# A change to a kernel

A Trainium2 kernel in Tile. Each change is traced through the code before it is run; then its result is given, and at the end why.

## The inputs

From the reference program:

~~~python
kernel_name = 'mk_adj_preln_d2_adj_256_6af9d3'
~~~

The reference program's inputs, by name, type and shape:

~~~text
x: float32 [128, 128, 256]
adj: float32 [128, 128, 128]
L0_gnn_weight: float32 [256, 256]
L0_gnn_bias: float32 [256]
L1_gnn_fc_w: float32 [256, 2048]
L1_gnn_fc_b: float32 [2048]
L1_gnn_q_w: float32 [256, 1]
L1_gnn_q_b: float32 [1]
L1_gnn_k_w: float32 [256, 1]
L1_gnn_k_b: float32 [1]
L1_gnn_fp_w: float32 [2048, 256]
L1_gnn_fp_b: float32 [256]
~~~

## The kernel

This version passes the check below. Lines that stand in the diff are not repeated here, as marked.

~~~python
from contextlib import ExitStack
import concourse.bass as bass
import concourse.tile as tile
from concourse import mybir
from concourse.bass import ts
# ... lines 6 to 11 stand in the diff
PSUM = bass.MemoryType.PSUM
P = 128
D = 256
NC = D // P
# ... lines 16 to 368 stand in the diff
~~~

## The check

Each version is built for the chip and then run in the instruction-level simulator with its race detector on. The run must end, and the outputs must be finite and agree with the reference within bounds. A version can fail by a data race, a semaphore race, a deadlock, NaN or inf, wrong values, a read of memory that it has not written, or a refusal by the build. The simulator fills memory that was never written with NaN and refuses most reads of bytes that still belong to an earlier tile. Tile gives a tile its slot at its first write; tiles of one tag take their slots in the order in which the code first writes them, while other ready work may be reordered; a deadlock over slots is found when the kernel is built. The race detector takes semaphore waits and drains, with what follows from them, as order. Queue order serves between TensorE's matmuls and transposes, except in the row-tile case below; on another engine it does not order a compute instruction's write after an earlier compute instruction's read, whatever the distance. It also counts as data races, when nothing orders them, two engines on one PSUM bank and 32-partition quadrant, reads included; two matmuls from different row tiles of one tiling mode into one bank and quadrant; and two Pool instructions in which different Q7 cores both read or both write the same 16 partitions, the cores being counted from each operand's start partition. A wait on an engine's compute instruction covers its earlier compute instructions. Most reads of SBUF or PSUM bytes last written under another tensor's name are refused, padding included.

## Change 1, to the kernel above

~~~diff
--- before.py
+++ after.py
@@ -6,6 +6,10 @@
 from concourse.masks import make_identity
 from concourse._compat import with_exitstack
 FP = mybir.dt.float32
+FPR = mybir.dt.float32r
+HP = mybir.dt.float16
+BF = mybir.dt.bfloat16
+I32 = mybir.dt.int32
 AF = mybir.ActivationFunctionType
 ALU = mybir.AluOpType
 AX = mybir.AxisListType
@@ -16,353 +20,633 @@
 H = 8
 HD = H * D
 GB = 4
-Q = 32
 NEG = -1000000000.0
 EPS = 1e-5
+W2 = 2 * (D + D + 2)
+PARTS = 3
+QK = 2 * H
+RG = QK * PARTS
+KR = 2 * RG
+H2_S = 2.0**11
+W_S = 2.0**13
+V_S = 2.0**-18
+AT_S = 2.0**15
+PERIOD = 9.6
+STEP = 0.001
+def _at(iteration, time):
+    return iteration * PERIOD + time
+GRAPH = {
+    "logits": _at(-2, 4.55),
+    "masked_0": _at(-2, 5.2),
+    "masked_1": _at(-2, 6.0),
+    "lowest": _at(-2, 7.0),
+    "leaky_0": _at(-2, 7.5),
+    "leaky_1": _at(-2, 8.8),
+    "exp_0": _at(-2, 8.2),
+    "exp_1": _at(-2, 8.6),
+    "exp_2": _at(-2, 9.0),
+    "exp_3": _at(-1, 0.0),
+    "exp_4": _at(-1, 0.4),
+    "exp_5": _at(-1, 0.8),
+    "exp_6": _at(-1, 1.9),
+    "exp_7": _at(-1, 2.3),
+    "inverse": _at(-1, 2.7),
+    "normalised": _at(-1, 3.0),
+    "a_hi": _at(-1, 4.9),
+    "a_lo": _at(-1, 5.9),
+    "a_turn": _at(-1, 8.3),
+    "v_0": _at(0, 0.0),
+    "v_hi_0": _at(0, 1.35),
+    "v_lo_0": _at(0, 1.9),
+    "v_1": _at(0, 1.3),
+    "v_hi_1": _at(0, 2.65),
+    "v_lo_1": _at(0, 3.2),
+    "v_2": _at(0, 5.0),
+    "v_hi_2": _at(0, 6.35),
+    "v_lo_2": _at(0, 6.9),
+    "v_3": _at(0, 6.3),
+    "v_hi_3": _at(0, 7.65),
+    "v_lo_3": _at(0, 8.2),
+    "attend_0": _at(1, 2.6),
+    "attend_1": _at(1, 7.6),
+    "z": _at(1, 9.1),
+}
+GROUP = {
+    "load_x": _at(-14, 0),
+    "load_adj": _at(-14, 0.1),
+    "stats0_01": _at(-13, 4.2),
+    "stats0_23": _at(-12, 4.2),
+    "norm0": _at(-12, 8.4),
+    "shift0": _at(-11, 0.1),
+    "relu0_01": _at(-11, 4.8),
+    "relu0_23": _at(-11, 6.9),
+    "bias": _at(-11, 8.4),
+    "ah_0": _at(-10, 3.9),
+    "ah_hi_0": _at(-10, 4.9),
+    "ah_lo_0": _at(-10, 5.4),
+    "ah_1": _at(-10, 8.9),
+    "ah_hi_1": _at(-9, 1.8),
+    "ah_lo_1": _at(-9, 2.3),
+    "layer0_0": _at(-8, 3.9),
+    "x1_0": _at(-8, 5.1),
+    "layer0_1": _at(-7, 3.9),
+    "x1_1": _at(-7, 5.1),
+    "mask": _at(-8, 8.4),
+    "stats1_01": _at(-7, 4.2),
+    "stats1_23": _at(-6, 4.2),
+    "norm1": _at(-6, 8.4),
+    "shift1": _at(-5, 0.1),
+    "relu1_01": _at(-5, 4.8),
+    "relu1_23": _at(-5, 6.9),
+    "h2_hi": _at(-4, 4.8),
+    "h2_lo": _at(-4, 5.8),
+    "h2_turn": _at(-4, 7.1),
+    "qk": _at(-3, 2.6),
+    "qk_sum": _at(-3, 3.8),
+    "qk_parts": _at(-3, 3.9),
+    "parts_turn": _at(-3, 8.9),
+    "sides": _at(-2, 1.6),
+    "spread_0": _at(-2, 1.7),
+    "spread_1": _at(-2, 5.9),
+    "bias1": _at(0, 8.4),
+    "squash": _at(6, 5.0),
+    "finish": _at(6, 8.4),
+}
+SETUP = _at(-4, 4.0)
 @with_exitstack
 def gnn_then_gat_kernel(
     ctx: ExitStack,
     tc: tile.TileContext,
     x: bass.AP,
     adj: bass.AP,
-    w0: bass.AP,
-    b0: bass.AP,
-    fc_w: bass.AP,
-    fc_b: bass.AP,
-    q_w: bass.AP,
-    q_b: bass.AP,
-    k_w: bass.AP,
-    k_b: bass.AP,
-    fp_w: bass.AP,
-    fp_b: bass.AP,
+    heads_w: bass.AP,
+    cols: bass.AP,
+    rows: bass.AP,
     out: bass.AP,
 ):
     nc = tc.nc
-    NG = x.shape[0] // GB
+    NG = x.shape[0]
+    NI = NG * GB
+    NK = HD // P
     const = ctx.enter_context(tc.tile_pool(name="const", bufs=1))
-    io = ctx.enter_context(tc.tile_pool(name="io", bufs=2))
+    gp = ctx.enter_context(tc.tile_pool(name="group", bufs=2))
+    at = ctx.enter_context(tc.tile_pool(name="graph", bufs=2))
+    small = ctx.enter_context(tc.tile_pool(name="small", bufs=3))
+    ps = ctx.enter_context(tc.tile_pool(name="ps", bufs=1, space=PSUM))
+    ctx.enter_context(tc.manual_schedule())
     ident = const.tile([P, P], FP, name="ident")
-    make_identity(nc, ident)
-    eps = const.tile([P, 1], FP, name="eps")
-    nc.vector.memset(eps, EPS)
-    w0_sb = const.tile([P, NC, D], FP, name="w0_sb")
-    nc.sync.dma_start(w0_sb, w0.rearrange("(c p) o -> p c o", p=P))
+    identb = const.tile([P, P], BF, name="identb")
+    mhalf = const.tile([P, GB], FP, name="mhalf")
+    cols_sb = const.tile([P, NC * D + NK], FP, name="cols")
     b0_bc = const.tile([P, D], FP, name="b0_bc")
-    nc.sync.dma_start(b0_bc, b0.partition_broadcast(P))
-    fpb_bc = const.tile([P, D], FP, name="fpb_bc")
-    nc.sync.dma_start(fpb_bc, fp_b.partition_broadcast(P))
-    wm = const.tile([P, NC, HD], FP, name="wm")
-    bm = const.tile([P, HD], FP, name="bm")
-    wqk = const.tile([P, NC, Q], FP, name="wqk")
-    nc.vector.memset(wqk, 0.0)
+    row = const.tile([1, D + 2], FP, name="row")
+    ones = const.tile([1, P], FP, name="ones")
+    w0h = const.tile([P, NC, D], FPR, name="w0h")
+    w0l = const.tile([P, NC, D], FPR, name="w0l")
+    wmh = const.tile([P, NC, HD], HP, name="wmh")
+    wml = const.tile([P, NC, HD], HP, name="wml")
+    wqh = const.tile([P, NC, QK], HP, name="wqh")
+    wql = const.tile([P, NC, QK], HP, name="wql")
+    cvec = const.tile([P, D], FP, name="cvec")
+    bqk = const.tile([P, QK], FP, name="bqk")
+    unscale_o = const.tile([P, 1], FP, name="unscale_o")
+    unscale_q = const.tile([P, 1], FP, name="unscale_q")
+    heads = const.tile([P, H], BF, name="heads")
     mq = const.tile([P, 1], FP, name="mq")
     mk = const.tile([P, 1], FP, name="mk")
-    lb = const.tile([P, 1], FP, name="lb")
-    rb = const.tile([P, 1], FP, name="rb")
-    heads = const.tile([P, H], FP, name="heads")
-    def load(g):
-        xg = io.tile([P, GB, D], FP, name="xg", tag="xg", bufs=3)
-        nc.sync.dma_start(xg, x[ts(g, GB)].rearrange("b n d -> n b d"))
-        ag = io.tile([P, GB, P], FP, name="ag", tag="ag", bufs=3)
-        nc.sync.dma_start(ag, adj[ts(g, GB)].rearrange("b n m -> n b m"))
-        return xg, ag
-    with tc.tile_pool(name="setup", bufs=1) as sp, tc.tile_pool(
-        name="setup_ps", bufs=2, space=PSUM
-    ) as spp:
-        NK = HD // P
-        fcw = sp.tile([P, NC, HD], FP, name="fcw")
-        nc.sync.dma_start(fcw, fc_w.rearrange("(c p) e -> p c e", p=P))
-        fpq = sp.tile([P, NK, D + 2], FP, name="fpq")
-        nc.sync.dma_start(fpq[:, :, 0:D], fp_w.rearrange("(k p) o -> p k o", p=P))
-        qk_col = sp.tile([P, NC, 2], FP, name="qk_col")
-        nc.sync.dma_start(qk_col[:, :, 0:1], q_w.rearrange("(c p) o -> p c o", p=P))
-        nc.sync.dma_start(qk_col[:, :, 1:2], k_w.rearrange("(c p) o -> p c o", p=P))
-        fcb = sp.tile([NK, P], FP, name="fcb")
-        nc.sync.dma_start(fcb, fc_b.rearrange("(k p) -> k p", p=P))
-        qkb = sp.tile([P, 2], FP, name="qkb")
-        nc.sync.dma_start(qkb[:, 0:1], q_b.partition_broadcast(P))
-        nc.sync.dma_start(qkb[:, 1:2], k_b.partition_broadcast(P))
-        for k in range(NK):
-            nc.gpsimd.tensor_copy(fpq[:, k, D : D + 2], qk_col[:, k % NC, :])
-        fcwT = sp.tile([P, NK, D], FP, name="fcwT")
-        for k2 in range(NK // 2):
-            tp = spp.tile([P, 2, NC, P], FP, name="tp", tag="tp")
-            for kk in range(2):
-                for c in range(NC):
-                    nc.tensor.transpose(tp[:, kk, c, :], fcw[:, c, ts(2 * k2 + kk, P)], ident)
-            nc.vector.tensor_copy(
-                fcwT[:, ts(k2, 2), :], tp.rearrange("p k c d -> p k (c d)")
-            )
+    mqg = const.tile([P, 2], FP, name="mqg")
+    mkg = const.tile([P, 2], FP, name="mkg")
+    def banks(name, tag, n=1, bufs=1, dtype=FP):
+        width = n * 2048 // mybir.dt.size(dtype)
+        return ps.tile([P, width], dtype, name=name, tag=tag, bufs=bufs)
+    def split_product(acc, pairs):
+        n = 3 * len(pairs)
+        i = 0
+        for (lh, ll), (rh, rl) in pairs:
+            for l, r in ((lh, rh), (lh, rl), (ll, rh)):
+                nc.tensor.matmul(acc, lhsT=l, rhs=r, start=(i == 0), stop=(i == n - 1))
+                i += 1
+    def row_constants():
+        make_identity(nc, ident)
+        nc.gpsimd.memset(mhalf, -0.5)
+        nc.gpsimd.memset(ones, 1.0)
+        nc.vector.tensor_copy(identb, ident)
+        sums = small.tile([P, H], FP, name="sums", tag="sums", bufs=1)
+        nc.vector.tensor_reduce(sums, ident.rearrange("p (g r) -> p r g", r=H), AX.X, ALU.add)
+        nc.vector.tensor_copy(heads, sums)
+        nc.vector.tensor_reduce(
+            mk, ident.rearrange("p (g t r) -> p t g r", t=2, r=H)[:, 1], AX.XY, ALU.add
+        )
+        nc.vector.tensor_scalar(mq, mk, -1.0, 1.0, ALU.mult, ALU.add)
+        half = small.tile([P, 2], FP, name="half", tag="half", bufs=1)
+        nc.vector.tensor_reduce(
+            half, ident[:, 0:KR].rearrange("p (t r) -> p t r", t=2), AX.X, ALU.add
+        )
+        nc.vector.tensor_scalar(mqg, half, mq, None, ALU.mult)
+        nc.vector.tensor_scalar(mkg, half, mk, None, ALU.mult)
+    def load_constants():
+        nc.sync.dma_start(cols_sb, cols)
+        nc.sync.dma_start(b0_bc, rows[0:D].partition_broadcast(P))
+        nc.sync.dma_start(row, rows[D : 2 * D + 2].unsqueeze(0))
+    def split_w0():
+        w0 = cols_sb[:, 0 : NC * D].rearrange("p (c o) -> p c o", c=NC)
+        nc.scalar.copy(w0h, w0)
+        nc.vector.tensor_tensor(w0l, w0, w0h.bitcast(FP), ALU.subtract)
+    fw = []
+    def load_weights():
+        for h in range(H):
+            tag, bufs = (("vh", 2), ("vl", 2), ("y", 3), ("a", 2))[h // 2]
+            t = at.tile([P, NC, W2 // NC], FP, name="fw", tag=tag, bufs=bufs)
+            nc.sync.dma_start(t, heads_w[h])
+            fw.append(t)
+    def prepare_weights():
+        wm = [
+            at.tile([P, 2, NC, D + 2], FP, name="wm", tag="aT", bufs=2)
+            if i < 2
+            else gp.tile([P, 2, NC, D + 2], FP, name="wm", tag="z", bufs=2)
+            for i in range(H // 2)
+        ]
+        gmh = small.tile([P, H * NC], FP, name="gmh", tag="gmh", bufs=1)
+        wq = const.tile([P, NC, QK], FP, name="wq")
         for h in range(H):
             for c in range(NC):
-                mp = spp.tile([P, D + 2], FP, name="mp", tag="mp")
+                mp = banks("mp", "v", bufs=3)[:, 0 : D + 2]
                 for kk in range(NC):
                     nc.tensor.matmul(
                         mp,
-                        lhsT=fcwT[:, NC * h + kk, ts(c, P)],
-                        rhs=fpq[:, NC * h + kk, :],
+                        lhsT=fw[h][:, kk, ts(c, P)],
+                        rhs=fw[h][:, kk, D : D + D + 2],
                         start=(kk == 0),
                         stop=(kk == NC - 1),
                     )
-                nc.scalar.copy(wm[:, c, ts(h, D)], mp[:, 0:D])
-                nc.vector.tensor_copy(wqk[:, c, h : h + 1], mp[:, D : D + 1])
-                nc.vector.tensor_copy(wqk[:, c, H + h : H + h + 1], mp[:, D + 1 : D + 2])
-        fcbT_ps = spp.tile([P, NK], FP, name="fcbT_ps", tag="tp")
-        nc.tensor.transpose(fcbT_ps, fcb, ident[0:NK, 0:NK])
-        fcbT = sp.tile([P, NK], FP, name="fcbT")
-        nc.vector.tensor_copy(fcbT, fcbT_ps)
-        fcb_bc = sp.tile([P, NK, P], FP, name="fcb_bc")
-        nc.vector.tensor_copy(fcb_bc, fcbT.unsqueeze(2).to_broadcast([P, NK, P]))
-        bqk = sp.tile([P, 2 * H], FP, name="bqk")
+                nc.scalar.copy(wm[h // 2][:, h % 2, c, :], mp)
+                i = NC * h + c
+                nc.vector.tensor_reduce(
+                    gmh[:, i : i + 1], mp[:, 0:D], AX.X, ALU.max, apply_absolute_value=True
+                )
+            nc.gpsimd.tensor_copy(
+                wq.rearrange("p c (t h) -> p c t h", t=2)[:, :, :, h],
+                wm[h // 2][:, h % 2, :, D : D + 2],
+            )
+        gm = small.tile([P, 2], FP, name="gm", tag="gm", bufs=1)
+        nc.vector.tensor_reduce(gm[:, 0:1], gmh, AX.X, ALU.max)
+        nc.vector.tensor_reduce(gm[:, 1:2], wq, AX.XY, ALU.max, apply_absolute_value=True)
+        gmb = small.tile([P, 2, P], FP, name="gmb", tag="gmb", bufs=1)
+        nc.vector.tensor_copy(gmb, gm.unsqueeze(2).to_broadcast([P, 2, P]))
+        gps = banks("gps", "p", bufs=2)[:, 0 : 2 * P].rearrange("p (t q) -> p t q", t=2)
+        for i in range(2):
+            nc.tensor.transpose(gps[:, i, :], gmb[:, i, :], ident)
+        top = small.tile([P, 2], FP, name="top", tag="top", bufs=1)
+        nc.vector.tensor_reduce(top, gps, AX.X, ALU.max)
+        nc.vector.tensor_scalar(top, top, 2.0**-100, 2.0**100, ALU.max, ALU.min)
+        nc.vector.tensor_scalar(
+            top.bitcast(I32), top.bitcast(I32), 0x7F800000, None, ALU.bitwise_and
+        )
+        scale = small.tile([P, 2], FP, name="scale", tag="scale", bufs=1)
+        nc.vector.reciprocal(scale, top)
+        nc.vector.tensor_scalar(scale, scale, W_S, None, ALU.mult)
+        nc.scalar.activation(wqh, wq, AF.Copy, scale=scale[:, 1:2])
+        nc.vector.scalar_tensor_tensor(wql, wq, scale[:, 1:2], wqh, ALU.mult, ALU.subtract)
+        nc.vector.tensor_scalar(unscale_q, top[:, 1:2], 1.0 / (W_S * H2_S), None, ALU.mult)
+        for i in range(H // 2):
+            w = wm[i].rearrange("p h c o -> p c h o")[:, :, :, 0:D]
+            hi = wmh[:, :, ts(i, 2 * D)].rearrange("p c (h o) -> p c h o", h=2)
+            lo = wml[:, :, ts(i, 2 * D)].rearrange("p c (h o) -> p c h o", h=2)
+            for c in range(NC):
+                nc.scalar.activation(hi[:, c], w[:, c], AF.Copy, scale=scale[:, 0:1])
+                nc.vector.scalar_tensor_tensor(
+                    lo[:, c], w[:, c], scale[:, 0:1], hi[:, c], ALU.mult, ALU.subtract
+                )
+        nc.vector.tensor_scalar(
+            unscale_o, top[:, 0:1], 1.0 / (W_S * V_S * AT_S), None, ALU.mult
+        )
+    def prepare_biases():
+        fcbT = cols_sb[:, NC * D : NC * D + NK]
+        sums = banks("sums_ps", "o")
+        sums_qk = sums[0:1, D : D + QK].rearrange("p (h t) -> p t h", t=2)
         for h in range(H):
-            bp = spp.tile([P, D + 2], FP, name="bp", tag="mp")
-            for kk in range(NC):
-                nc.tensor.matmul(
-                    bp,
-                    lhsT=fcb_bc[:, NC * h + kk, :],
-                    rhs=fpq[:, NC * h + kk, :],
-                    start=(kk == 0),
-                    stop=(kk == NC - 1),
-                )
-            nc.scalar.copy(bm[:, ts(h, D)], bp[:, 0:D])
-            nc.vector.tensor_scalar(bqk[:, h : h + 1], bp[:, D : D + 1], qkb[:, 0:1], None, ALU.add)
-            nc.vector.tensor_scalar(
-                bqk[:, H + h : H + h + 1], bp[:, D + 1 : D + 2], qkb[:, 1:2], None, ALU.add
-            )
-        rows = sp.tile([P, Q], FP, name="rows")
-        nc.vector.tensor_reduce(
-            rows, ident.rearrange("p (g r) -> p r g", r=Q), AX.X, ALU.add
-        )
-        nc.vector.tensor_reduce(mq, rows[:, 0:H], AX.X, ALU.add)
-        nc.vector.tensor_reduce(mk, rows[:, H : 2 * H], AX.X, ALU.add)
-        nc.vector.tensor_tensor(heads, rows[:, 0:H], rows[:, H : 2 * H], ALU.add)
-        sel = sp.tile([P, 2 * H], FP, name="sel")
-        nc.vector.tensor_tensor(sel, rows[:, 0 : 2 * H], bqk, ALU.mult)
-        bias = sp.tile([P, 1], FP, name="bias")
-        nc.vector.tensor_reduce(bias, sel, AX.X, ALU.add)
-        nc.vector.scalar_tensor_tensor(lb, bias, mq, mk, ALU.mult, ALU.add)
-        nc.vector.scalar_tensor_tensor(rb, bias, mk, mq, ALU.mult, ALU.add)
-    gp = ctx.enter_context(tc.tile_pool(name="group", bufs=2))
-    at = ctx.enter_context(tc.tile_pool(name="attention", bufs=2))
-    small = ctx.enter_context(tc.tile_pool(name="small", bufs=3))
-    ps_l = ctx.enter_context(tc.tile_pool(name="ps_l", bufs=1, space=PSUM))
-    ps_m = ctx.enter_context(tc.tile_pool(name="ps_m", bufs=3, space=PSUM))
-    ps_t = ctx.enter_context(tc.tile_pool(name="ps_t", bufs=2, space=PSUM))
-    ps_o = ctx.enter_context(tc.tile_pool(name="ps_o", bufs=1, space=PSUM))
-    def norm_relu(src, dst):
-        st = small.tile([P, GB, 6], FP, name="st", tag="st")
-        mv = small.tile([P, GB, 2], FP, name="mv", tag="mv")
-        for b in range(GB):
-            nc.vector.bn_stats(st[:, b, :], src[:, b, :])
-            nc.vector.bn_aggr(mv[:, b, :], st[:, b, :])
-        rstd = small.tile([P, GB], FP, name="rstd", tag="rstd")
-        nc.scalar.activation(rstd, mv[:, :, 1], AF.Sqrt, bias=eps)
-        nc.vector.reciprocal(rstd, rstd)
-        for b in range(GB):
-            nc.vector.tensor_scalar(
-                dst[:, b, :], src[:, b, :], mv[:, b, 0:1], 0.0, ALU.subtract, ALU.max
-            )
-            nc.scalar.activation(
-                dst[:, b, :], dst[:, b, :], AF.Copy, scale=rstd[:, b : b + 1]
-            )
-    def pre_a(g):
-        s = {}
-        s["xg"], s["ag"] = load(g)
-        s["h"] = gp.tile([P, GB, D], FP, name="h", tag="h")
-        norm_relu(s["xg"], s["h"])
-        nc.gpsimd.tensor_tensor(
-            s["xg"], s["xg"], b0_bc.unsqueeze(1).to_broadcast([P, GB, D]), ALU.add
-        )
-        tp = ps_m.tile([P, GB, P], FP, name="adj_ps", tag="m")
-        for b in range(GB):
-            nc.tensor.transpose(tp[:, b, :], s["ag"][:, b, :], ident)
-        s["adjT"] = gp.tile([P, GB, P], FP, name="adjT", tag="adjT")
-        nc.scalar.copy(s["adjT"], tp)
-        s["mask"] = gp.tile([P, GB, P], FP, name="mask", tag="mask")
-        nc.gpsimd.tensor_scalar(s["mask"], s["ag"], -1.0, -NEG, ALU.add, ALU.mult)
-        return s
-    def pre_b1(s):
-        s["ahT"] = gp.tile([P, GB, NC, P], FP, name="ahT", tag="ahT")
-        for b2 in range(GB // 2):
-            pp = ps_m.tile([P, 2, NC, P], FP, name="ah_ps", tag="m")
-            for bb in range(2):
-                b = 2 * b2 + bb
-                for c in range(NC):
-                    nc.tensor.matmul(
-                        pp[:, bb, c, :],
-                        lhsT=s["h"][:, b, ts(c, P)],
-                        rhs=s["adjT"][:, b, :],
-                        start=True,
-                        stop=True,
-                    )
-            nc.scalar.copy(s["ahT"][:, ts(b2, 2)], pp)
-    def pre_b2(s):
-        s["x1"] = gp.tile([P, GB, D], FP, name="x1", tag="x1")
-        for b2 in range(GB // 2):
-            op = ps_m.tile([P, 2, D], FP, name="x1_ps", tag="m")
-            for bb in range(2):
-                for c in range(NC):
-                    nc.tensor.matmul(
-                        op[:, bb, :],
-                        lhsT=s["ahT"][:, 2 * b2 + bb, c, :],
-                        rhs=w0_sb[:, c, :],
-                        start=(c == 0),
-                        stop=(c == NC - 1),
-                    )
-            nc.vector.tensor_tensor(
-                s["x1"][:, ts(b2, 2), :], op, s["xg"][:, ts(b2, 2), :], ALU.add
-            )
-        s["h2"] = gp.tile([P, GB, D], FP, name="h2", tag="h2")
-        norm_relu(s["x1"], s["h2"])
-    def pre_c1(s):
-        s["h2T"] = gp.tile([P, GB, NC, P], FP, name="h2T", tag="h2T")
-        for b2 in range(GB // 2):
-            tp = ps_m.tile([P, 2, NC, P], FP, name="h2T_ps", tag="m")
-            for bb in range(2):
-                for c in range(NC):
-                    nc.tensor.transpose(
-                        tp[:, bb, c, :], s["h2"][:, 2 * b2 + bb, ts(c, P)], ident
-                    )
-            nc.scalar.copy(s["h2T"][:, ts(b2, 2)], tp)
-        nc.gpsimd.tensor_tensor(
-            s["h2"], s["h2"], fpb_bc.unsqueeze(1).to_broadcast([P, GB, D]), ALU.add
-        )
-    def pre_c2(s):
-        qk = ps_m.tile([P, P], FP, name="qk_ps", tag="m")
-        for b in range(GB):
             for c in range(NC):
                 nc.tensor.matmul(
-                    qk[ts(b, Q), :],
-                    lhsT=wqk[:, c, :],
-                    rhs=s["h2T"][:, b, c, :],
+                    sums[0:1, D + 2 * h : D + 2 * h + 2],
+                    lhsT=fcbT[:, NC * h + c : NC * h + c + 1],
+                    rhs=fw[h][:, c, 2 * D : 2 * D + 2],
                     start=(c == 0),
                     stop=(c == NC - 1),
                 )
-        s["left"] = gp.tile([P, P], FP, name="left", tag="left")
-        nc.vector.tensor_scalar(s["left"], qk, mq, lb, ALU.mult, ALU.add)
-        kr = small.tile([P, P], FP, name="kr", tag="kr")
-        nc.vector.tensor_scalar(kr, qk, mk, rb, ALU.mult, ALU.add)
-        s["right"] = gp.tile([P, H, P], FP, name="right", tag="right")
+        for k in range(NK):
+            nc.tensor.matmul(
+                sums[0:1, 0:D],
+                lhsT=fcbT[:, k : k + 1],
+                rhs=fw[k // NC][:, k % NC, D : 2 * D],
+                start=(k == 0),
+                stop=(k == NK - 1),
+            )
+        total = small.tile([1, D + QK], FP, name="biases", tag="biases", bufs=1)
+        nc.vector.tensor_tensor(total[:, 0:D], sums[0:1, 0:D], row[:, 0:D], ALU.add)
+        nc.vector.tensor_scalar(total[:, 0:D], total[:, 0:D], H2_S, None, ALU.mult)
+        nc.vector.tensor_tensor(
+            total[:, D : D + QK].rearrange("p (t h) -> p t h", t=2),
+            sums_qk,
+            row[:, D : D + 2].unsqueeze(2).to_broadcast([1, 2, H]),
+            ALU.add,
+        )
+        bc = banks("bc_ps", "p", bufs=2)[:, 0 : D + QK]
+        nc.tensor.matmul(bc, lhsT=ones, rhs=total, start=True, stop=True)
+        nc.vector.tensor_copy(cvec, bc[:, 0:D])
+        nc.vector.tensor_copy(bqk, bc[:, D : D + QK])
+    def load_x(s):
+        s["xb"] = gp.tile([P, GB, D], FP, name="xb", tag="xb", bufs=3)
+        nc.sync.dma_start(s["xb"], x[s["g"]])
+    def load_adj(s):
+        s["adj"] = gp.tile([P, 2, GB, P], FP, name="adj", tag="adj", bufs=3)
+        nc.sync.dma_start(s["adj"], adj[s["g"]])
+    def stats(s, layer, bs):
+        key = f"mv{layer}"
+        if key not in s:
+            s[key] = small.tile([P, GB, 2], FP, name=key, tag=key)
+        src = s["x1"] if layer else s["xb"]
+        for b in bs:
+            st = small.tile([P, 6], FP, name="st", tag="st", bufs=4)
+            nc.vector.bn_stats(st, src[:, b, :])
+            nc.vector.bn_aggr(s[key][:, b, :], st)
+    def norm(s, layer):
+        scale = H2_S if layer else 1.0
+        r = small.tile([P, GB], FP, name="rstd", tag=f"rstd{layer}")
+        nc.gpsimd.tensor_scalar(r, s[f"mv{layer}"][:, :, 1], EPS, scale**-2, ALU.add, ALU.mult)
+        nc.gpsimd.tensor_tensor(r, r, mhalf, ALU.pow)
+        s[f"rstd{layer}"] = r
+    def shift(s, layer):
+        s["nmr"] = small.tile([P, GB], FP, name="nmr", tag=f"nmr{layer}")
+        nc.vector.scalar_tensor_tensor(
+            s["nmr"], s[f"mv{layer}"][:, :, 0], -1.0, s[f"rstd{layer}"], ALU.mult, ALU.mult
+        )
+    def relu(s, layer, bs):
+        key = "h2" if layer else "h"
+        if key not in s:
+            s[key] = gp.tile([P, GB, D], FP, name=key, tag=key, bufs=3 if layer else 1)
+        src = s["x1"] if layer else s["xb"]
+        for b in bs:
+            nc.scalar.activation(
+                s[key][:, b, :],
+                src[:, b, :],
+                AF.Relu,
+                bias=s["nmr"][:, b : b + 1],
+                scale=s[f"rstd{layer}"][:, b : b + 1],
+            )
+    def mask(s):
+        s["mask"] = gp.tile([P, GB, P], FP, name="mask", tag="mask", bufs=3)
+        nc.gpsimd.tensor_scalar(s["mask"], s["adj"][:, 0], -1.0, -NEG, ALU.add, ALU.mult)
+    def add_b0(s):
         nc.gpsimd.tensor_tensor(
-            s["right"],
-            heads.unsqueeze(2).to_broadcast([P, H, P]),
-            kr.unsqueeze(1).to_broadcast([P, H, P]),
+            s["xb"], s["xb"], b0_bc.unsqueeze(1).to_broadcast([P, GB, D]), ALU.add
+        )
+    def adj_h(s, b2):
+        s["ah"] = banks("ah_ps", "p", bufs=2).rearrange("p (b c n) -> p b c n", b=2, c=NC)
+        for bb in range(2):
+            for c in range(NC):
+                nc.tensor.matmul(
+                    s["ah"][:, bb, c, :],
+                    lhsT=s["h"][:, 2 * b2 + bb, ts(c, P)],
+                    rhs=s["adj"][:, 1, 2 * b2 + bb, :],
+                    start=True,
+                    stop=True,
+                )
+    def keep_ah_hi(s, b2):
+        s["ahh", b2] = gp.tile([P, 2, NC, P], FPR, name="ahh", tag="ahh", bufs=2)
+        nc.scalar.copy(s["ahh", b2], s["ah"])
+    def keep_ah_lo(s, b2):
+        s["ahl", b2] = gp.tile([P, 2, NC, P], FPR, name="ahl", tag="ahl", bufs=2)
+        nc.vector.tensor_tensor(
+            s["ahl", b2], s["ah"], s["ahh", b2].bitcast(FP), ALU.subtract
+        )
+    def layer0(s, b2):
+        s["x1_ps"] = banks("x1_ps", "p", bufs=2).rearrange("p (b d) -> p b d", b=2)
+        hi, lo = s["ahh", b2], s["ahl", b2]
+        for bb in range(2):
+            split_product(
+                s["x1_ps"][:, bb, :],
+                [
+                    ((hi[:, bb, c, :], lo[:, bb, c, :]), (w0h[:, c, :], w0l[:, c, :]))
+                    for c in range(NC)
+                ],
+            )
+    def keep_x1(s, b2):
+        if "x1" not in s:
+            s["x1"] = gp.tile([P, GB, D], FP, name="x1", tag="x1", bufs=4)
+        nc.vector.tensor_tensor(
+            s["x1"][:, ts(b2, 2), :], s["x1_ps"], s["xb"][:, ts(b2, 2), :], ALU.add
+        )
+    def h2_hi(s):
+        s["h2s"] = gp.tile([P, 2, GB, D], HP, name="h2s", tag="h2s", bufs=1)
+        nc.scalar.copy(s["h2s"][:, 0], s["h2"])
+    def h2_lo(s):
+        nc.vector.tensor_tensor(s["h2s"][:, 1], s["h2"], s["h2s"][:, 0], ALU.subtract)
+    def turn_h2(s):
+        s["h2T"] = gp.tile([P, 2, GB, NC, P], HP, name="h2T", tag="h2T", bufs=3)
+        nc.sync.dma_start(
+            s["h2T"].rearrange("p t b c n -> p (t b c) n"),
+            s["h2s"].rearrange("p t b d -> p (t b d)"),
+            transpose=True,
+        )
+    def h2_parts(s, b, c):
+        return s["h2T"][:, 0, b, c, :], s["h2T"][:, 1, b, c, :]
+    def add_cvec(s):
+        nc.gpsimd.tensor_tensor(
+            s["h2"], s["h2"], cvec.unsqueeze(1).to_broadcast([P, GB, D]), ALU.add
+        )
+    def qk_product(s):
+        s["qk_ps"] = banks("qk_ps", "p", bufs=2)[:, 0 : GB * QK].rearrange(
+            "p (b r) -> p b r", b=GB
+        )
+        for b in range(GB):
+            split_product(
+                s["qk_ps"][:, b, :],
+                [(h2_parts(s, b, c), (wqh[:, c, :], wql[:, c, :])) for c in range(NC)],
+            )
+    def qk_sum(s):
+        s["qk"] = small.tile([P, GB, QK], FP, name="qk", tag="qk")
+        nc.vector.scalar_tensor_tensor(
+            s["qk"], s["qk_ps"], unscale_q, bqk.unsqueeze(1).to_broadcast([P, GB, QK]),
+            ALU.mult, ALU.add,
+        )
+    def qk_parts(s):
+        r = s["qk"]
+        s["parts"] = small.tile([P, GB, PARTS, QK], BF, name="parts", tag="parts", bufs=2)
+        for n in range(PARTS):
+            part = s["parts"][:, :, n, :]
+            nc.gpsimd.tensor_copy(part, r)
+            if n < PARTS - 1:
+                rest = small.tile([P, GB, QK], FP, name="qk", tag="qk")
+                nc.gpsimd.tensor_tensor(rest, r, part, ALU.subtract)
+                r = rest
+    def turn_parts(s):
+        s["parts_ps"] = banks("parts_ps", "p", bufs=2, dtype=BF)[:, 0 : 2 * P].rearrange(
+            "p (t n) -> p t n", t=2
+        )
+        parts = s["parts"].rearrange("p (t b) n r -> p t (b n r)", b=2)
+        for t in range(2):
+            nc.tensor.transpose(s["parts_ps"][0:KR, t, :], parts[:, t, :], identb)
+    def sides(s):
+        parts = s["parts_ps"][0:KR]
+        s["kr"] = small.tile([P, 2, P], BF, name="kr", tag="kr", bufs=2)
+        nc.scalar.activation(s["kr"][0:KR], parts, AF.Identity, scale=mk[0:KR], bias=mq[0:KR])
+        s["left"] = gp.tile([P, 2, 2, P], BF, name="left", tag="left", bufs=2)
+        for b in range(2):
+            nc.scalar.activation(
+                s["left"][0:KR, b], parts, AF.Identity,
+                scale=mqg[0:KR, b : b + 1], bias=mkg[0:KR, b : b + 1],
+            )
+    def spread(s, t):
+        if t == 0:
+            s["right"] = gp.tile([P, 2, H, P], BF, name="right", tag="right", bufs=2)
+        nc.gpsimd.tensor_tensor(
+            s["right"][0:KR, t],
+            heads[0:KR].unsqueeze(2).to_broadcast([KR, H, P]),
+            s["kr"][0:KR, t].unsqueeze(1).to_broadcast([KR, H, P]),
             ALU.mult,
         )
-    def softmax(s, b):
-        lp = ps_l.tile([P, H, P], FP, name="logits", tag="l")
+    def squash(s, bs):
+        z = s["z"][:, bs[0] : bs[-1] + 1]
+        nc.scalar.activation(z, z, AF.Tanh, scale=0.5 / H2_S)
+    def finish(s, bs):
+        z = s["z"][:, bs[0] : bs[-1] + 1]
+        nc.gpsimd.tensor_scalar(z, z, 0.5, 0.5, ALU.mult, ALU.add)
+        nc.gpsimd.tensor_tensor(z, z, s["x1"][:, bs[0] : bs[-1] + 1], ALU.add)
+        nc.sync.dma_start(out[s["g"]][:, bs[0] : bs[-1] + 1], z)
+    def logits(d):
+        s, b = d["s"], d["b"]
+        lp = banks("logits", "l", n=2).rearrange("p (h m) -> p h m", m=P)
         for half in range(2):
             hs = ts(half, H // 2)
             nc.tensor.matmul(
                 lp[:, hs, :],
-                lhsT=s["left"][ts(b, Q), :],
-                rhs=s["right"][ts(b, Q), hs, :],
+                lhsT=s["left"][0:KR, b % 2, b // 2, :],
+                rhs=s["right"][0:KR, b // 2, hs, :],
                 start=True,
                 stop=True,
             )
-        a = at.tile([P, H, P], FP, name="attn", tag="attn", bufs=3)
-        nc.vector.tensor_tensor(
-            a, lp, s["mask"][:, b, :].unsqueeze(1).to_broadcast([P, H, P]), ALU.add
-        )
-        nc.vector.scalar_tensor_tensor(a, a, 0.01, a, ALU.mult, ALU.max)
-        nmax = small.tile([P, H], FP, name="nmax", tag="nmax")
-        nc.vector.tensor_reduce(nmax, a, AX.X, ALU.max, negate=True)
-        total = small.tile([P, H], FP, name="total", tag="total")
-        for h in range(H):
-            nc.scalar.activation(
-                a[:, h, :], a[:, h, :], AF.Exp,
-                bias=nmax[:, h : h + 1], accum_out=total[:, h : h + 1],
-            )
-        nc.vector.reciprocal(total, total)
-        nc.gpsimd.tensor_tensor(a, a, total.unsqueeze(2).to_broadcast([P, H, P]), ALU.mult)
-        return a
-    def values(s, b, vt, blocks):
-        for n in blocks:
-            vp = ps_m.tile([P, 512], FP, name="v_ps", tag="m")
-            for c in range(NC):
+        d["logits"] = lp
+    def masked(d, half):
+        if half == 0:
+            d["y"] = at.tile([P, H, P], FP, name="y", tag="y", bufs=3)
+            d["mx"] = small.tile([P, H], FP, name="mx", tag="mx")
+        for h in range(half * H // 2, (half + 1) * H // 2):
+            nc.vector.tensor_tensor_reduce(
+                d["y"][:, h, :], d["logits"][:, h, :], d["s"]["mask"][:, d["b"], :],
+                op0=ALU.add, op1=ALU.max, scale=1.0, scalar=-3.0e38,
+                accum_out=d["mx"][:, h : h + 1],
+            )
+    def lowest(d):
+        mx = d["mx"]
+        nc.vector.tensor_scalar(mx, mx, -1.0, None, ALU.mult)
+        d["nmx"] = small.tile([P, H], FP, name="nmx", tag="nmx")
+        nc.vector.scalar_tensor_tensor(d["nmx"], mx, 0.01, mx, ALU.mult, ALU.min)
+        d["total"] = small.tile([P, H], FP, name="total", tag="total")
+    def leaky(d, half):
+        y = d["y"][:, ts(half, H // 2), :]
+        nc.vector.scalar_tensor_tensor(y, y, 0.01, y, ALU.mult, ALU.max)
+    def exp(d, h):
+        y = d["y"][:, h, :]
+        nc.scalar.activation(
+            y, y, AF.Exp, bias=d["nmx"][:, h : h + 1], accum_out=d["total"][:, h : h + 1]
+        )
+    def inverse(d):
+        nc.vector.tensor_scalar(d["total"], d["total"], 1.0 / AT_S, None, ALU.mult)
+        nc.vector.reciprocal(d["total"], d["total"])
+    def normalised(d):
+        nc.gpsimd.tensor_tensor(
+            d["y"], d["y"], d["total"].unsqueeze(2).to_broadcast([P, H, P]), ALU.mult
+        )
+    def a_hi(d):
+        d["a"] = at.tile([P, 2, H, P], HP, name="a", tag="a", bufs=2)
+        nc.scalar.copy(d["a"][:, 0], d["y"])
+    def a_lo(d):
+        nc.gpsimd.tensor_tensor(d["a"][:, 1], d["y"], d["a"][:, 0], ALU.subtract)
+    def turn_a(d):
+        d["aT"] = at.tile([P, 2, H, P], HP, name="aT", tag="aT", bufs=2)
+        nc.sync.dma_start(
+            d["aT"].rearrange("p t h n -> p (t h) n"),
+            d["a"].rearrange("p t h n -> p (t h n)"),
+            transpose=True,
+        )
+    def values(d, n):
+        vp = banks("v_ps", "v", bufs=3)
+        split_product(
+            vp,
+            [
+                (h2_parts(d["s"], d["b"], c), (wmh[:, c, ts(n, 512)], wml[:, c, ts(n, 512)]))
+                for c in range(NC)
+            ],
+        )
+        d["vp", n] = vp
+    def v_hi(d, n):
+        if n == 0:
+            for name in ("vh", "vl"):
+                d[name] = at.tile([P, HD], HP, name=name, tag=name, bufs=2)
+        nc.scalar.activation(d["vh"][:, ts(n, 512)], d["vp", n], AF.Copy, scale=V_S)
+    def v_lo(d, n):
+        nc.vector.scalar_tensor_tensor(
+            d["vl"][:, ts(n, 512)], d["vp", n], V_S, d["vh"][:, ts(n, 512)],
+            ALU.mult, ALU.subtract,
+        )
+    def attend(d, half):
+        if half == 0:
+            d["o"] = banks("o_ps", "o")[:, 0:D]
+        for h in range(half * H // 2, (half + 1) * H // 2):
+            ah, al = d["aT"][:, 0, h, :], d["aT"][:, 1, h, :]
+            vh, vl = d["vh"][:, ts(h, D)], d["vl"][:, ts(h, D)]
+            for i, (l, r) in enumerate(((ah, vh), (ah, vl), (al, vh))):
                 nc.tensor.matmul(
-                    vp,
-                    lhsT=s["h2T"][:, b, c, :],
-                    rhs=wm[:, c, ts(n, 512)],
-                    start=(c == 0),
-                    stop=(c == NC - 1),
+                    d["o"],
+                    lhsT=l,
+                    rhs=r,
+                    start=(h == 0 and i == 0),
+                    stop=(h == H - 1 and i == 2),
                 )
-            nc.vector.tensor_tensor(vt[:, ts(n, 512)], vp, bm[:, ts(n, 512)], ALU.add)
-    def attend(s, b, vt, a):
-        aT = at.tile([P, H, P], FP, name="attnT", tag="attnT")
-        for half in range(2):
-            tp = ps_t.tile([P, H // 2, P], FP, name="attnT_ps", tag="t")
-            for hh in range(H // 2):
-                nc.tensor.transpose(tp[:, hh, :], a[:, half * (H // 2) + hh, :], ident)
-            nc.scalar.copy(aT[:, ts(half, H // 2), :], tp)
-        op = ps_o.tile([P, D], FP, name="o_ps", tag="o")
-        for h in range(H):
-            nc.tensor.matmul(
-                op, lhsT=aT[:, h, :], rhs=vt[:, ts(h, D)], start=(h == 0), stop=(h == H - 1)
-            )
-        nc.vector.tensor_tensor(s["z"][:, b, :], op, s["h2"][:, b, :], ALU.add)
-    def finish(s, g):
-        nc.scalar.activation(s["z"], s["z"], AF.Sigmoid)
-        nc.gpsimd.tensor_tensor(s["z"], s["z"], s["x1"], ALU.add)
-        nc.sync.dma_start(out[ts(g, GB)].rearrange("b n d -> n b d"), s["z"])
-    cur = pre_a(0)
-    pre_b1(cur)
-    pre_b2(cur)
-    pre_c1(cur)
-    pre_c2(cur)
-    a = softmax(cur, 0)
-    last = None
-    for g in range(NG):
-        more = g + 1 < NG
-        nxt = None
-        cur["z"] = gp.tile([P, GB, D], FP, name="z", tag="z")
-        for b in range(GB):
-            vt = at.tile([P, HD], FP, name="v", tag="v")
-            a_next = None
-            if b < GB - 1:
-                a_next = softmax(cur, b + 1)
-            if more and b == 0:
-                nxt = pre_a(g + 1)
-            if more and b == 1:
-                pre_b1(nxt)
-            if more and b == 2:
-                pre_c1(nxt)
-            values(cur, b, vt, range(0, 2))
-            if more and b == 1:
-                pre_b2(nxt)
-            if more and b == 2:
-                pre_c2(nxt)
-            if b == 1 and last is not None:
-                finish(last, g - 1)
-            if b == GB - 1 and more:
-                a_next = softmax(nxt, 0)
-            values(cur, b, vt, range(2, 4))
-            attend(cur, b, vt, a)
-            a = a_next
-        last, cur = cur, nxt
-    finish(last, NG - 1)
-_INS = [
-    "x", "adj", "L0_gnn_weight", "L0_gnn_bias", "L1_gnn_fc_w", "L1_gnn_fc_b", "L1_gnn_q_w",
-    "L1_gnn_q_b", "L1_gnn_k_w", "L1_gnn_k_b", "L1_gnn_fp_w", "L1_gnn_fp_b",
-]
-_OUTS = [((128, 128, 256), "float32")]
+    def keep_z(d):
+        s, b = d["s"], d["b"]
+        if b == 0:
+            s["z"] = gp.tile([P, GB, D], FP, name="z", tag="z", bufs=2)
+        nc.vector.scalar_tensor_tensor(
+            s["z"][:, b, :], d["o"], unscale_o, s["h2"][:, b, :], ALU.mult, ALU.add
+        )
+    GRAPH_WORK = {
+        "logits": (logits,), "masked_0": (masked, 0), "masked_1": (masked, 1),
+        "lowest": (lowest,), "leaky_0": (leaky, 0), "leaky_1": (leaky, 1),
+        "inverse": (inverse,), "normalised": (normalised,), "a_hi": (a_hi,), "a_lo": (a_lo,),
+        "a_turn": (turn_a,), "attend_0": (attend, 0), "attend_1": (attend, 1), "z": (keep_z,),
+        **{f"exp_{h}": (exp, h) for h in range(H)},
+        **{f"v_{n}": (values, n) for n in range(4)},
+        **{f"v_hi_{n}": (v_hi, n) for n in range(4)},
+        **{f"v_lo_{n}": (v_lo, n) for n in range(4)},
+    }
+    ALL = range(GB)
+    GROUP_WORK = {
+        "load_x": (load_x,), "load_adj": (load_adj,), "mask": (mask,), "bias": (add_b0,),
+        "stats0_01": (stats, 0, (0, 1)), "stats0_23": (stats, 0, (2, 3)), "norm0": (norm, 0),
+        "shift0": (shift, 0), "relu0_01": (relu, 0, (0, 1)), "relu0_23": (relu, 0, (2, 3)),
+        "stats1_01": (stats, 1, (0, 1)), "stats1_23": (stats, 1, (2, 3)), "norm1": (norm, 1),
+        "shift1": (shift, 1), "relu1_01": (relu, 1, (0, 1)), "relu1_23": (relu, 1, (2, 3)),
+        "ah_0": (adj_h, 0), "ah_hi_0": (keep_ah_hi, 0), "ah_lo_0": (keep_ah_lo, 0),
+        "ah_1": (adj_h, 1), "ah_hi_1": (keep_ah_hi, 1), "ah_lo_1": (keep_ah_lo, 1),
+        "layer0_0": (layer0, 0), "x1_0": (keep_x1, 0), "layer0_1": (layer0, 1),
+        "x1_1": (keep_x1, 1), "h2_hi": (h2_hi,), "h2_lo": (h2_lo,), "h2_turn": (turn_h2,),
+        "bias1": (add_cvec,), "qk": (qk_product,), "qk_sum": (qk_sum,), "qk_parts": (qk_parts,),
+        "parts_turn": (turn_parts,), "sides": (sides,), "spread_0": (spread, 0),
+        "spread_1": (spread, 1), "squash": (squash, ALL), "finish": (finish, ALL),
+    }
+    plan = []
+    def put(time, work, *args):
+        plan.append((time, len(plan), work, args))
+    groups = [{"g": g} for g in range(NG)]
+    graphs = [{"s": groups[i // GB], "b": i % GB} for i in range(NI)]
+    start = GROUP["load_x"]
+    put(start - 1, row_constants)
+    put(start + 0.2, load_constants)
+    put(start + 0.3, load_weights)
+    put(start + 0.4, split_w0)
+    put(SETUP, prepare_weights)
+    put(SETUP, prepare_biases)
+    for g, s in enumerate(groups):
+        last = g == NG - 1
+        for name, (work, *args) in GROUP_WORK.items():
+            if not (last and name in ("squash", "finish")):
+                put(GB * g * PERIOD + GROUP[name], work, s, *args)
+    for i, d in enumerate(graphs):
+        for name, (work, *args) in GRAPH_WORK.items():
+            put(i * PERIOD + GRAPH[name], work, d, *args)
+        if d["s"] is groups[-1]:
+            time = i * PERIOD + GRAPH["z"]
+            put(time, squash, d["s"], (d["b"],))
+            put(time, finish, d["s"], (d["b"],))
+    for _, _, work, args in sorted(plan, key=lambda p: p[:2]):
+        work(*args)
+def _layout(inputs):
+    import numpy as np
+    a = {n: np.asarray(v) for n, v in inputs.items()}
+    ng = a["x"].shape[0] // GB
+    adj = a["adj"].reshape(ng, GB, P, P)
+    qk_w = np.concatenate([a["L1_gnn_q_w"], a["L1_gnn_k_w"]], axis=1).reshape(1, NC, P, 2)
+    heads_w = np.concatenate(
+        [
+            a["L1_gnn_fc_w"].T.reshape(H, NC, P, D),
+            a["L1_gnn_fp_w"].reshape(H, NC, P, D),
+            np.broadcast_to(qk_w, (H, NC, P, 2)),
+        ],
+        axis=3,
+    )
+    arrays = {
+        "x": a["x"].reshape(ng, GB, P, D).transpose(0, 2, 1, 3),
+        "adj": np.stack([adj.transpose(0, 2, 1, 3), adj.transpose(0, 3, 1, 2)], axis=2),
+        "heads_w": heads_w.transpose(0, 2, 1, 3),
+        "cols": np.concatenate(
+            [
+                a["L0_gnn_weight"].reshape(NC, P, D).transpose(1, 0, 2).reshape(P, NC * D),
+                a["L1_gnn_fc_b"].reshape(HD // P, P).T,
+            ],
+            axis=1,
+        ),
+        "rows": np.concatenate(
+            [a["L0_gnn_bias"], a["L1_gnn_fp_b"], a["L1_gnn_q_b"], a["L1_gnn_k_b"]]
+        ),
+    }
+    return {n: np.ascontiguousarray(v) for n, v in arrays.items()}
 def kernel(**inputs):
-    import numpy as _np
     import concourse.bacc as _bacc
     import concourse.tile as _tile
+    import numpy as _np
     from concourse import mybir as _mybir
     from concourse.bass_utils import run_bass_kernel_spmd as _run
     nc = _bacc.Bacc("TRN2", target_bir_lowering=False, num_devices=1)
     arrays, args = {}, []
-    for name in _INS:
-        a = _np.ascontiguousarray(inputs[name])
-        arrays[f"in_{name}_dram"] = a
-        args.append(nc.dram_tensor(f"in_{name}_dram", a.shape, _mybir.dt.from_np(a.dtype), kind="ExternalInput").ap())
-    for i, (shape, dtype) in enumerate(_OUTS):
-        dt = _mybir.dt.from_np(_np.dtype(dtype))
-        args.append(nc.dram_tensor(f"out_{i}_dram", shape, dt, kind="ExternalOutput").ap())
+    for name, v in _layout(inputs).items():
+        arrays[f"in_{name}_dram"] = v
+        dt = _mybir.dt.from_np(v.dtype)
+        args.append(nc.dram_tensor(f"in_{name}_dram", v.shape, dt, kind="ExternalInput").ap())
+    shape = arrays["in_x_dram"].shape
+    args.append(nc.dram_tensor("out_0_dram", shape, _mybir.dt.float32, kind="ExternalOutput").ap())
     with _tile.TileContext(nc) as tc:
         gnn_then_gat_kernel(tc, *args)
     r = _run(nc, [arrays], core_ids=[0])
-    got = tuple(r.results[0][f"out_{i}_dram"] for i in range(len(_OUTS)))
-    return got[0]
+    out = r.results[0]["out_0_dram"]
+    return _np.ascontiguousarray(out.transpose(0, 2, 1, 3)).reshape(shape[0] * GB, P, D)
~~~

### Trace

**Step 1, the hunks.**
- Header: adds FPR, HP, BF and I32 names.
- Constants: the `Q` blocks go. `KR = 96`, power-of-two scales and the time tables `GRAPH` and `GROUP` arrive, with period 9.6.
- Pools: const, group, graph, small, and `ps` with tags p (2 bufs), v (3), l (1 buf of 2 banks) and o (1). `tc.manual_schedule()` is entered.
- Setup: weights are folded per head from `fw` tiles lent by tags vh, vl, y and a; `wm` borrows aT and z.
- Group work: statistics, pow-based rstd, relu, split fp32r layer 0, fp16 split h2, DMA transposes, and bf16 three-part q/k.
- Graph work: logits with K=96, masked max, exp, fp16 attention and values, three-product sums.
- Driver: a sorted plan, a host `_layout`, and a transposed output.

**Step 2, space.** PSUM: 2 + 3 + 2 + 1 = 8 banks, exactly full. SBUF per partition: const is about 27.5 KB. The group pool is 12288·4 (xb, adj, h2, h2T) + 4096 (h) + 6144 (mask) + 8192 (ahh, ahl) + 16384 (x1) + 4096 (h2s) + 2048 (left) + 8192 (right) + 8256 (z, sized by `wm`'s 4128) = 106560. The graph pool is 4128·3 + 4128·6 + 4128·2 = 45408. Small is under 10 KB. The total is near 190 KB against about 208 KB, with room.

**Step 3, slots in SBUF.** If instructions go out in plan order, does any first write come before the last use of the tile `bufs` earlier? The group period is 38.4.
- xb lives from −134.4 to `x1_1` at −62.1: 72.3 < 115.2.
- adj lives to `mask` at −68.4: 65.9 < 115.2.
- h, one slot: −100.8 to `ah_1` at −87.1: 13.7 < 38.4.
- x1, four slots: −71.7 to `finish` at 66.0: 137.7 < 153.6.
- h2: −43.2 to graph 3's `z` at 47.5: 90.7 < 115.2.
- mask: −68.4 to 15.6: 84 < 115.2. h2T: −31.3 to 35.1, fits.
- ahh takes two tiles per group. `ah_hi_0` at −91.1 is read at −72.9 and the next group's write is at −52.7; `ah_hi_1` at −84.6 is read at −63.3. Both fit.
- z: 18.7 to 66.0, 47.3 < 76.8.

Per graph, period 9.6: aT, two slots, lives from −1.3 to `attend_1` at 17.2. That is 18.5 < 19.2, the tightest. vh is 15.85 < 19.2, and y is 10.3 < 28.8. The borrowed tiles end in setup at −34.4, before y at −14, a at −4.7, aT at −1.3, vh at 1.35 and z at 18.7. All close by these times.

**Step 4, slots in PSUM.** Tag v: v_0 0.0–1.9, v_1 1.3–3.2, v_2 5.0–6.9, v_3 6.3–8.2; at most two live. Tag o: 12.2–18.7, next at 21.8. Tag l: 4.55–6.0. Tag p, by iteration modulo 4: layer0_0 at 0:3.9–5.1; qk at 1:2.6–3.8; layer0_1 at 1:3.9–5.1; parts at 1:8.9 to 2:1.6; ah_0 at 2:3.9–5.4; ah_1 at 2:8.9 to 3:2.3. None overlap.

Setup at −34.4 falls between group 1's `layer0_0` (−34.5) and `x1_0` (−33.3). `x1_ps` then holds one p slot while `gps` and then `bc` need one. `gps` is last read by the reduce into `top`, before `bc` is written, so the other slot returns to the free pool. This is safe unless allocation insisted on strict rotation; slots come from a free pool.

**Step 5, data order.** Are values produced before use? `add_b0` at −97.2 follows `relu0_23` at −98.7 and precedes `x1_0`. `stats1_01` at −63.0 precedes `x1_1` at −62.1 but reads only b 0 and 1, written by `x1_0`. `add_cvec` at 8.4 follows both h2 splits and precedes the first `z` at 18.7. `qk` at −26.2 follows setup and `turn_h2` at −31.3. `exp_0..3` follow `leaky_0`, and `exp_4` at 0.4 follows `leaky_1`. `squash` for the last group ties with `z` but has a later plan index. Nothing reads early.

**Step 6, logits algebra.** Transposed row p = b·48 + part·16 + t·8 + h. `heads[p,r]` is 1 for p%8 = r, and `mk` is 1 for odd groups of eight. `kr` is the k part on k rows and 1 on q rows. `left` for half b is the q part on q rows and 1 on k rows, 0 in the other half through `half`. The product per head is q_n + k_m, summed over three parts. `wq`'s (t h) order matches `bqk`'s `(h t) -> t h` view. Rows 96–127 of kr, left and right are unwritten, but every read is `[0:KR]`.

**Step 7, weights and scales.** `heads_w` gives fw[p, kk, 0:256] = fc_w transposed, then fp, then q/k; columns D to D+258 match `mp`. Contraction over e is correct. `top` is a power of two with max < 2·top, so scaled weights stay below 16384. h2·2^11 is at most about 16·2048 = 32768, inside fp16. v is 2^6·v/top, bounded by 64·512 = 32768. Attention is at most 2^15. The output is 2^21/top, times top/2^10 = 2^11, equal to H2_S. `tanh(0.5/H2_S·z)·0.5+0.5` is the sigmoid. cvec holds the folded fc bias plus fp bias, valid because attention sums to one.

**Step 8, softmax.** `mx` is the max of y; `nmx = min(0.01·(−mx), −mx)` is the negated leaky maximum, leaky being monotone. Masked entries reach about −1e7 and vanish.

**Step 9, accumulation bits.** The Trainium skill's PSUM page says a first matmul clears the bits of the whole bank in its quadrants. In `sums`, `qk_ps` and `x1_ps`, each group finishes before the next starts, so no partial sum is overwritten. `parts_ps` is a bf16 transpose with 128 contiguous columns, all in aligned pairs.

**Step 10, legality.** Every Pool operand is SBUF: qk was evacuated by VectorE. Vector ops have at most one PSUM tensor. The DMA transposes are 2-byte, into SBUF, all on sync, hence one stream, as the DMA page requires. The fp32r operands are written as fp32r tiles. The bf16 `heads` is reduced in fp32 first. Pow on Pool, `tensor_tensor_reduce` and the int32 mask immediate are acceptances by the builder on which the Trainium skill does not decide. Bank sharing between ACT and DVE (`v_hi`, `v_lo`) is serialised by the tracked tiles.

**Step 11, weighing.** No fault was followed to an end. The riskiest new access is the reuse of aT after 18.5 of 19.2 units, closed by `"attend_1": _at(1, 7.6)` before the next `a_turn` for that slot at 17.9. Remaining doubt lies with builder refusals and the setup's p slot. The forecast is a pass.

Verdict before the run: it passes the check (chance of passing: 78 in 100).

### Result

The version passed the check.

## Why change 1 passed

A near version deadlocked:

~~~text
DeadlockException: Deadlock detected!
Tile fw_131 (needed by I-132, InstDMACopy from kernel.py::202) is waiting for a slot of tag 'y' of pool 'graph' (bufs=3); all of that tag's slots are held by fw_121, fw_123, fw_129.
If the tiles on a line above must be live at the same time, raise bufs= for their tag or give some of them another tag.
  line 650, in kernel: with _tile.TileContext(nc) as tc:
~~~

From that version to this one:

~~~diff
--- before.py
+++ after.py
@@ -196,8 +196,6 @@
     def load_weights():
         for h in range(H):
-            t = at.tile(
-                [P, NC, W2 // NC], FP, name="fw", tag=("vh", "vl", "y", "y")[h % 4],
-                bufs=3 if h % 4 > 1 else 2,
-            )
+            tag, bufs = (("vh", 2), ("vl", 2), ("y", 3), ("a", 2))[h // 2]
+            t = at.tile([P, NC, W2 // NC], FP, name="fw", tag=tag, bufs=bufs)
             nc.sync.dma_start(t, heads_w[h])
             fw.append(t)
~~~

The likeliest place to break was the eight `fw` weight tiles, which borrow slots from tags meant for graph work. `load_weights` writes all eight at `start + 0.3`. None can be released before `SETUP`: `prepare_weights` reads `fw[h]` for every head, and `prepare_biases` reads all eight again through `fw[k // NC]`. So each tag needs as many slots as it has `fw` tiles.

The passing line `(("vh", 2), ("vl", 2), ("y", 3), ("a", 2))[h // 2]` gives two tiles to each of four tags, holding 2, 2, 3 and 2 slots. The nine slots cover eight tiles.

The near version chose by `h % 4`. Heads 2, 3, 6 and 7 all fell on `y`, with `bufs=3`. The message shows that: `fw_121`, `fw_123`, `fw_129` hold the slots and `fw_131` waits; these are likely heads 2, 3, 6 and 7. Their release needs setup reads in `prepare_biases`, which TensorE, its order fixed by `manual_schedule`, issues after the `prepare_weights` matmuls that read the waiting `fw_131`. The build found this, so no program existed.

The rule, that tiles live together need a slot each, comes from the message.

After setup the borrowed slots return long before `y` is first written at −14.0, `a` at −4.7 and `vh` at 1.35.

The trace in hindsight. The forecast was right. Step 3 decided it in part: it timed the borrowed tiles' end, "in setup at −34.4, before y at −14", which recounts correctly. It never counted the eight `fw` tiles live together against the slots of their tags, which is where the near version deadlocked. Step 11 therefore named the reuse of `aT`, 18.5 of 19.2 units, as the riskiest access.



Step 4's free `p` slot during setup agrees with the build having found no deadlock. Step 10 left pow on Pool, `tensor_tensor_reduce` and the int32 mask immediate to the builder; the pass settles that build and simulator accept them, nothing about the chip.

To carry over. When setup tiles borrow tags from a later phase, count per tag how many are live together until their last reader, here the bias products, against `bufs`, besides checking when they end.
